# A change to a kernel

A Trainium2 kernel in Tile for eight cores. Each change is traced through the code before it is run; then its result is given, and at the end why.

## The inputs

From the reference program:

~~~python
kernel_name = 'mk_sandwich_d2_jaxref_r8_ad774d'
~~~

The reference program's inputs, by name, type and shape, before any split over the cores:

~~~text
L0_attn_hidden_states: bfloat16 [8, 256, 256]
L0_attn_w_qkv: bfloat16 [256, 768]
L0_attn_b_qkv: bfloat16 [768]
L0_attn_w_proj: bfloat16 [256, 256]
L0_attn_b_proj: bfloat16 [256]
L0_ffn_router_w: bfloat16 [256, 64]
L0_ffn_router_bias: bfloat16 [64]
L0_ffn_wg: bfloat16 [64, 256, 64]
L0_ffn_wu: bfloat16 [64, 256, 64]
L0_ffn_wd: bfloat16 [64, 64, 256]
L0_ffn_swg: bfloat16 [2, 256, 256]
L0_ffn_swu: bfloat16 [2, 256, 256]
L0_ffn_swd: bfloat16 [2, 256, 256]
L1_attn_W_in: bfloat16 [9248, 256]
L1_attn_conv_w: bfloat16 [512, 1, 4]
L1_attn_conv_b: bfloat16 [512]
L1_attn_A_log: bfloat16 [32]
L1_attn_D_param: bfloat16 [512]
L1_attn_dt_bias: bfloat16 [32]
L1_attn_W_out: bfloat16 [256, 512]
L1_ffn_W0: bfloat16 [1024, 256]
L1_ffn_bias0: bfloat16 [1024]
L1_ffn_W1: bfloat16 [256, 1024]
L1_ffn_bias1: bfloat16 [256]
~~~

## The kernel

This version passes the check below.

~~~python
import math
import numpy as np
import ml_dtypes
from concourse import mybir
import concourse.bass as bass
BF = mybir.dt.bfloat16
F32 = mybir.dt.float32
ACTF = mybir.ActivationFunctionType
ALU = mybir.AluOpType
AX = mybir.AxisListType
def input_shard_spec():
    return {"L0_attn_hidden_states": (("core_a", "core_b", "hbm"), None, None)}
def _consts():
    bf = ml_dtypes.bfloat16
    ident = np.eye(128, dtype=np.float32)
    q = np.arange(128)
    mask = np.where(q[None, :] <= q[:, None], 0.0, -1.0e30).astype(np.float32)
    rows = np.zeros((2, 1280), np.float32)
    rows[0, 0:256] = 1.0
    rows[1, 0:256] = np.arange(256)
    slopes = np.float32([2.0 ** (-0.5 * (i + 1)) for i in range(16)])
    for h in range(16):
        r = slopes[h]
        for s in range(3):
            v = np.float32(np.asarray(r, bf))
            rows[0, 256 + 32 * h + 17 + s] = v
            r = np.float32(r - v)
            rows[1, 768 + 32 * h + 17 + s] = 1.0
        rows[0, 768 + 32 * h + 16] = 1.0
    eh = np.zeros((128, 32), np.float32)
    for s in range(3):
        for h in range(32):
            eh[(0, 64, 96)[s] + h, h] = 1.0
    big = np.concatenate([ident, mask, eh], axis=1).astype(bf)
    rows = rows.astype(bf)
    tri = (q[:, None] <= q[None, :]).astype(np.float32)
    tri2 = (q[:, None] > q[None, :]).astype(np.float32)
    return big, rows, np.concatenate([tri, tri2], axis=1).astype(np.float32)
def kernel(tc, ins, outs):
    nc = tc.nc
    out = outs[0]
    PE, V, A, G = nc.tensor, nc.vector, nc.scalar, nc.gpsimd
    cb_np, row_np, tri_np = _consts()
    row_d = nc.inline_tensor(row_np, name="kconst_row")
    cb_d = nc.inline_tensor(cb_np, name="kconst_bf")
    tri_d = nc.inline_tensor(tri_np, name="kconst_f32")
    def bcast(ap1d, n):
        return bass.AP(tensor=ap1d.tensor, offset=ap1d.offset, ap=[[0, 128], [1, n]])
    from contextlib import ExitStack
    with ExitStack() as es:
        wp = es.enter_context(tc.tile_pool(name="wp", bufs=1))
        sp = es.enter_context(tc.tile_pool(name="sp", bufs=2))
        sm = es.enter_context(tc.tile_pool(name="sm", bufs=2))
        rot = es.enter_context(tc.tile_pool(name="rot", bufs=4))
        pw = es.enter_context(tc.tile_pool(name="pw", bufs=4, space=bass.MemoryType.PSUM))
        pp = es.enter_context(tc.tile_pool(name="pp", bufs=1, space=bass.MemoryType.PSUM))
        pa = es.enter_context(tc.tile_pool(name="pa", bufs=2, space=bass.MemoryType.PSUM))
        def wk(dt=F32):
            return pw.tile([128, 512 if dt == F32 else 1024], dt, name="wk", tag="wk")
        def pk(t, dt=F32):
            return pp.tile([128, 512 if dt == F32 else 1024], dt, name=f"pk{t}", tag=f"pk{t}")
        def acc():
            return pa.tile([128, 512], F32, name="acc", tag="acc")
        def warm(ps, n):
            for _ in range(n):
                PE.matmul(ps[:], ident, zer[:, 0:1].broadcast_to([128, 512]), start=True, stop=True, skip_group_check=True)
        x_in = ins["L0_attn_hidden_states"]
        cst = wp.tile([128, 288], BF, name="cst")
        rowc = wp.tile([128, 1280], BF, name="rowc")
        bA = wp.tile([128, 1024], BF, name="bA")
        wqkv = wp.tile([128, 2, 768], BF, name="wqkv")
        va = wp.tile([128, 2, 16, 17], BF, name="va")
        mhalf = wp.tile([128, 1], F32, name="mhalf")
        bB = wp.tile([128, 1824], BF, name="bB")
        zer = wp.tile([128, 272], BF, name="zer")
        wqp = wp.tile([128, 2, 16, 32], BF, name="wqp", tag="at_wqp")
        wkp = wp.tile([128, 2, 16, 32], BF, name="wkp", tag="at_wkp")
        npads = [wp.tile([128, 512], BF, name=f"npad{t}") for t in range(2)]
        xball = wp.tile([128, 2, 256], BF, name="xball")
        xb = [xball[:, t, :] for t in range(2)]
        nc.sync.dma_start(out=xball[:], in_=x_in[0].rearrange("(t p) n -> p t n", t=2))
        nc.sync.dma_start(out=wqkv[:], in_=ins["L0_attn_w_qkv"].rearrange("(k p) n -> p k n", k=2))
        G.memset(mhalf[:], -0.5)
        G.memset(rowc[:], 0.0)
        V.memset(wkp[:], 0.0)
        V.memset(bA[:], 0.0)
        V.memset(wqp[:], 0.0)
        A.dma_start(out=cst[:], in_=cb_d[:, :])
        nc.sync.dma_start(out=rowc[0:2, :], in_=row_d[:, :])
        nc.sync.dma_start(out=bA[0:1, 0:768], in_=ins["L0_attn_b_qkv"].rearrange("(o n) -> o n", o=1))
        nc.sync.dma_start(out=bA[0:1, 768:1024], in_=ins["L0_attn_b_proj"].rearrange("(o n) -> o n", o=1))
        A.preload_act_table_set("exp_and_others")
        V.memset(zer[:], 0.0)
        G.memset(bB[:], 0.0)
        ident, mask, eh = cst[:, 0:128], cst[:, 128:256], cst[:, 256:288]
        posrow, browq, browk = rowc[:, 0:256], rowc[:, 256:768], rowc[:, 768:1280]
        onesrow = rowc[:, 0:128]
        wproj = wp.tile([128, 2, 256], BF, name="wproj")
        nc.sync.dma_start(out=wproj[:], in_=ins["L0_attn_w_proj"].rearrange("(k p) n -> p k n", k=2))
        rw = wp.tile([128, 2, 64], BF, name="rw")
        nc.sync.dma_start(out=rw[:], in_=ins["L0_ffn_router_w"].rearrange("(p k) n -> p k n", k=2))
        rbias = wp.tile([128, 64], BF, name="rbias")
        nc.sync.dma_start(out=rbias[:], in_=bcast(ins["L0_ffn_router_bias"][:], 64))
        alog = wp.tile([128, 32], BF, name="alog")
        nc.sync.dma_start(out=alog[:], in_=bcast(ins["L1_attn_A_log"][:], 32))
        Win = ins["L1_attn_W_in"]
        cw = wp.tile([128, 512, 4], BF, name="cw")
        wvT = wp.tile([128, 2, 512], BF, name="wvT")
        nc.sync.dma_start(out=cw[:].rearrange("p a b -> p (a b)"), in_=bcast(ins["L1_attn_conv_w"][:, :, :].flatten(), 2048))
        nc.sync.dma_start_transpose(out=wvT[:], in_=Win[0:512, :])
        swg = wp.tile([128, 2, 2, 256], BF, name="swg")
        nc.sync.dma_start(out=swg[:], in_=ins["L0_ffn_swg"].rearrange("s (p k) f -> p s k f", k=2))
        swu = wp.tile([128, 2, 2, 256], BF, name="swu")
        nc.sync.dma_start(out=swu[:], in_=ins["L0_ffn_swu"].rearrange("s (p k) f -> p s k f", k=2))
        swd = wp.tile([128, 4, 256], BF, name="swd")
        nc.sync.dma_start(out=swd[:], in_=ins["L0_ffn_swd"].rearrange("s (m p) d -> p (s m) d", p=128))
        NCH = 8
        NTANH = 3
        wg, wu, wd = [], [], []
        for c in range(NCH):
            a = wp.tile([128, 8, 2, 64], BF, name=f"wg{c}")
            nc.sync.dma_start(out=a[:], in_=ins["L0_ffn_wg"][8 * c:8 * c + 8].rearrange("e (p k) f -> p e k f", k=2))
            b = wp.tile([128, 8, 2, 64], BF, name=f"wu{c}")
            nc.sync.dma_start(out=b[:], in_=ins["L0_ffn_wu"][8 * c:8 * c + 8].rearrange("e (p k) f -> p e k f", k=2))
            d = wp.tile([128, 4, 256], BF, name=f"wd{c}")
            nc.sync.dma_start(out=d[:], in_=ins["L0_ffn_wd"][8 * c:8 * c + 8].rearrange("(m e) f d -> (e f) m d", e=2))
            wg.append(a)
            wu.append(b)
            wd.append(d)
        tri = wp.tile([128, 256], F32, name="tri")
        nc.sync.dma_start(out=tri[:], in_=tri_d[:, :])
        Dbc = wp.tile([128, 512], BF, name="Dbc")
        nc.sync.dma_start(out=Dbc[:], in_=bcast(ins["L1_attn_D_param"][:], 512))
        for nm, o, n in (("L1_attn_conv_b", 0, 512), ("L1_attn_dt_bias", 512, 32), ("L1_ffn_bias0", 544, 1024), ("L1_ffn_bias1", 1568, 256)):
            nc.sync.dma_start(out=bB[0:1, o:o + n], in_=ins[nm].rearrange("(o n) -> o n", o=1))
        wgtT = wp.tile([128, 2, 512], BF, name="wgtT")
        nc.sync.dma_start_transpose(out=wgtT[:], in_=Win[512:1024, :])
        wdtT = wp.tile([128, 2, 32], BF, name="wdtT")
        nc.sync.dma_start_transpose(out=wdtT[:], in_=Win[9216:9248, :])
        wBT, wCT = [], []
        for c in range(4):
            a = wp.tile([128, 2, 1024], BF, name=f"wBT{c}", tag=f"wBTt{c}")
            nc.sync.dma_start_transpose(out=a[:], in_=Win[1024 + 1024 * c:2048 + 1024 * c, :])
            b = wp.tile([128, 2, 1024], BF, name=f"wCT{c}")
            nc.sync.dma_start_transpose(out=b[:], in_=Win[5120 + 1024 * c:6144 + 1024 * c, :])
            wBT.append(a)
            wCT.append(b)
        woT = wp.tile([128, 4, 256], BF, name="woT")
        nc.sync.dma_start_transpose(out=woT[:], in_=ins["L1_attn_W_out"][:, :])
        w0T = []
        w1T = []
        for k in range(2):
            a = wp.tile([128, 1, 1024], BF, name=f"w0T{k}")
            nc.sync.dma_start_transpose(out=a[:], in_=ins["L1_ffn_W0"][:, 128 * k:128 * k + 128])
            w0T.append(a[:, 0, :])
            a = wp.tile([128, 4, 256], BF, name=f"w1T{k}")
            nc.sync.dma_start_transpose(out=a[:], in_=ins["L1_ffn_W1"][:, 512 * k:512 * k + 512])
            w1T.append(a)
        qT = wp.tile([128, 4, 256], BF, name="qT", tag="at_qT")
        kT = wp.tile([128, 4, 256], BF, name="kT", tag="at_kT")
        def rstd(mv):
            rs = sm.tile([128, 1], F32, name="rs", tag="rs", bufs=4)
            ve = sm.tile([128, 1], F32, name="ve", tag="ve", bufs=4)
            V.tensor_scalar(ve[:], mv[:, 1:2], 1e-5, None, op0=ALU.add)
            G.tensor_tensor(rs[:], ve[:], mhalf[:], op=ALU.pow)
            return rs
        def stats(src):
            st = sm.tile([128, 6], F32, name="st", tag="st", bufs=4)
            V.bn_stats(out=st[:], in_=src)
            mv = sm.tile([128, 2], F32, name="mv", tag="mv", bufs=4)
            V.bn_aggr(out=mv[:], in_=st[:])
            return mv, rstd(mv)
        def norm(src, dst):
            mv, rs = stats(src)
            V.tensor_scalar(dst, src, mv[:, 0:1], rs[:], op0=ALU.subtract, op1=ALU.mult)
        def post(y, xold, name):
            mv, rs = stats(y)
            tmp = sp.tile([128, 256], F32, name="lnt", tag="lnt")
            V.tensor_scalar(tmp[:], y, mv[:, 0:1], None, op0=ALU.subtract)
            xn = sp.tile([128, 256], F32, name=name, tag="x2" if name == "x2" else "x13")
            V.scalar_tensor_tensor(xn[:], tmp[:], rs[:], xold, op0=ALU.mult, op1=ALU.add)
            return xn
        def transT(t, src_aps, dst, eng, ps=None):
            ps = pk(t, BF) if ps is None else ps
            n = len(src_aps)
            for i, s in enumerate(src_aps):
                PE.transpose(ps[:, 128 * i:128 * i + 128], s, ident)
            o = ps[:, 0:128 * n].rearrange("p (k n) -> p k n", k=n)
            if eng is A:
                A.copy(dst, o)
            else:
                V.tensor_copy(dst, o)
        def v4(ps):
            return ps[:].rearrange("p (a b) -> p a b", a=4)
        wj = wp.tile([128, 4, 2, 512], BF, name="wj")
        aexp = wp.tile([128, 32], F32, name="aexp")
        def attn(t):
            T = slice(128 * t, 128 * t + 128)
            def banks(diag, lhs, rhs):
                bks = [wk() for _ in range(4)]
                if diag:
                    for i in range(4):
                        PE.matmul(v4(bks[i]), lhs, rhs.rearrange("p (o n) -> p o n", o=1).broadcast_to([128, 4, 128]), start=True, stop=True)
                return bks
            if t == 0:
                b1 = banks(True, ident, mask)
            xn = sp.tile([128, 256], BF, name="xn1", tag="xn", bufs=3)
            mv, rs = stats(xb[t])
            yield
            V.tensor_scalar(xn[:], xb[t], mv[:, 0:1], rs[:], op0=ALU.subtract, op1=ALU.mult)
            xT = sp.tile([128, 2, 128], BF, name="x1T", tag="xT", bufs=4)
            transT(t, [xn[:, 0:128], xn[:, 128:256]], xT[:], V)
            yield
            def vproj():
                ps = pk(1 - t)
                for k in range(2):
                    PE.matmul(ps[:, 0:256], xT[:, k, :], wqkv[:, k, 512:768], start=(k == 0), stop=False)
                PE.matmul(ps[:, 0:256], onesrow, bA[:, 512:768], start=False, stop=True)
                A.copy(va[:, t, :, 0:16], ps[:, 0:256].rearrange("p (h d) -> p h d", h=16))
            for (w, br, dst) in ((wkp, browk, kT), (wqp, browq, qT)):
                ps = pk(0 if w is wkp else 1)
                for m in range(4):
                    o = ps[:, 128 * m:128 * m + 128]
                    for k in range(2):
                        PE.matmul(o, w[:, k, 4 * m:4 * m + 4, :], xT[:, k, :], start=(k == 0), stop=False)
                    PE.matmul(o, br[:, 128 * m:128 * m + 128], posrow[:, T], start=False, stop=True)
                A.copy(dst[:, :, T], v4(ps))
                if t == 1 and w is wqp:
                    vproj()
                yield
            mx = []
            blocks = [(kt, i) for kt in range(t + 1) for i in range(4)]
            bks = {}
            def score(n):
                kt, i = blocks[n]
                K = slice(128 * kt, 128 * kt + 128)
                if t == 0:
                    bk = b1[i]
                else:
                    bk = pk(i % 2)
                    if kt == t:
                        warm(bk, 1 if i in (0, 1) else 0)
                        PE.matmul(v4(bk), ident, mask.rearrange("p (o n) -> p o n", o=1).broadcast_to([128, 4, 128]), start=True, stop=True)
                for m in range(4):
                    R = slice(32 * i, 32 * i + 32)
                    PE.matmul(bk[:, 128 * m:128 * m + 128], qT[R, m, T], kT[R, m, K], start=(kt != t), stop=True, skip_group_check=True)
                bks[n] = bk
            def reduce(n):
                kt, i = blocks[n]
                if i == 0:
                    mx.append(sm.tile([128, 4, 4], F32, name="nm", tag="nm"))
                V.tensor_reduce(mx[kt][:, :, i], v4(bks.pop(n)), axis=AX.X, op=ALU.max, negate=True)
            if t == 0:
                for n in range(4):
                    score(n)
                    reduce(n)
                yield
                vproj()
                yield
            else:
                score(0)
                yield
                for n in range(8):
                    if n < 7:
                        score(n + 1)
                    reduce(n)
                    yield
            if t == 0:
                b2 = banks(True, mask, ident)
            npad = npads[t]
            dst = npad[:].rearrange("p (a b) -> p a b", a=16)[:, :, 16]
            if t == 0:
                V.tensor_copy(dst, mx[0][:].rearrange("p a b -> p (a b)"))
            else:
                V.tensor_tensor(dst, mx[0][:].rearrange("p a b -> p (a b)"), mx[1][:].rearrange("p a b -> p (a b)"), op=ALU.min)
            yield
            if t == 1:
                b2 = banks(True, mask, ident)
            ps = pa.tile([128, 1024], BF, name="npT", tag="acc") if t == 0 else pk(1, BF)
            for m in range(4):
                PE.transpose(ps[:, 128 * m:128 * m + 128], npad[:, 128 * m:128 * m + 128], ident)
            q2 = sp.tile([128, 4, 128], BF, name="q2", tag="w1k", bufs=4)
            V.tensor_tensor(q2[:], qT[:, :, T], ps[:, 0:512].rearrange("p (a b) -> p a b", a=4), op=ALU.add)
            yield
            av = acc()
            PE.matmul(av[:, 0:272], ident, zer[:], start=True, stop=True, skip_group_check=True)
            blocks2 = [(kt, i) for kt in range(t, -1, -1) for i in range(4)]
            n = len(blocks2)
            ps_ = {}
            for idx in range(n + 4):
                if idx < n:
                    kt, i = blocks2[idx]
                    K = slice(128 * kt, 128 * kt + 128)
                    bk = b2[i] if kt == t else wk()
                    for m in range(4):
                        R = slice(32 * i, 32 * i + 32)
                        PE.matmul(bk[:, 128 * m:128 * m + 128], kT[R, m, K], q2[R, m, :], start=(kt != t), stop=True, skip_group_check=True)
                    p = rot.tile([128, 4, 128], BF, name="P", tag="P", bufs=5)
                    A.activation(p[:], v4(bk), ACTF.Exp)
                    ps_[idx] = p
                if idx >= 4:
                    kt, i = blocks2[idx - 4]
                    p = ps_.pop(idx - 4)
                    for m in range(4):
                        h = 4 * m + i
                        PE.matmul(av[:, 17 * h:17 * h + 17], p[:, m, :], va[:, kt, h, :], start=False, stop=True, skip_group_check=True)
                if t == 1 and idx == 3:
                    warm(pk(1), 4)
                if t == 1 and idx == 5:
                    warm(pk(1), 2)
                if idx in ((0, 1, 2, 3, 5) if t == 0 else (3, 5, 7)):
                    yield
            yield
            av3 = av[:, 0:272].rearrange("p (h d) -> p h d", h=16)
            ri = sm.tile([128, 16], F32, name="ri", tag="ri")
            V.reciprocal(ri[:], av3[:, :, 16])
            at = sp.tile([128, 256], BF, name="at", tag="at")
            V.tensor_tensor(at[:].rearrange("p (h d) -> p h d", h=16), av3[:, :, 0:16], ri[:].rearrange("p (h o) -> p h o", o=1).broadcast_to([128, 16, 16]), op=ALU.mult)
            yield
            if t == 1:
                warm(pk(1), 2)
            aT = sp.tile([128, 2, 128], BF, name="aT", tag="xT", bufs=4)
            transT(t, [at[:, 0:128], at[:, 128:256]], aT[:], V, wk(BF) if t == 0 else pk(1, BF))
            yield
            y = pk(t)
            for k in range(2):
                PE.matmul(y[:, 0:256], aT[:, k, :], wproj[:, k, :], start=(k == 0), stop=False)
            PE.matmul(y[:, 0:256], onesrow, bA[:, 768:1024], start=False, stop=True)
            mv, rs = stats(y[:, 0:256])
            tmp = sp.tile([128, 256], F32, name="lnt", tag="lnt")
            V.tensor_scalar(tmp[:], y[:, 0:256], mv[:, 0:1], None, op0=ALU.subtract)
            yield
            xn = sp.tile([128, 256], F32, name="x1", tag="x13")
            V.scalar_tensor_tensor(xn[:], tmp[:], rs[:], xb[t], op0=ALU.mult, op1=ALU.add)
            X1[t] = xn
            yield
        def moe(t):
            x1 = X1[t]
            xn = sp.tile([128, 256], BF, name="xn2", tag="xn", bufs=3)
            mv, rs = stats(x1[:])
            if t == 1:
                yield
            V.tensor_scalar(xn[:], x1[:], mv[:, 0:1], rs[:], op0=ALU.subtract, op1=ALU.mult)
            xn_k = xn[:].rearrange("p (n k) -> p k n", k=2)
            xT = sp.tile([128, 2, 128], BF, name="x2T", tag="xT", bufs=4)
            transT(t, [xn_k[:, 0, :], xn_k[:, 1, :]], xT[:], V)
            yield
            lg = pk(t)
            for k in range(2):
                PE.matmul(lg[:, 0:64], xT[:, k, :], rw[:, k, :], start=(k == 0), stop=(k == 1))
            sel = sm.tile([128, 64], F32, name="sel", tag="sel")
            V.tensor_tensor(sel[:], lg[:, 0:64], rbias[:], op=ALU.add)
            m8 = sm.tile([128, 8], F32, name="m8", tag="m8")
            V.max(m8[:], sel[:])
            nmx = sm.tile([128, 1], F32, name="nmx", tag="nmx")
            V.tensor_reduce(nmx[:], lg[:, 0:64], axis=AX.X, op=ALU.max, negate=True)
            ee = sm.tile([128, 64], F32, name="ee", tag="ee")
            A.activation(ee[:], lg[:, 0:64], ACTF.Exp, bias=nmx[:])
            em = sm.tile([128, 64], F32, name="em", tag="em")
            ssum = sm.tile([128, 1], F32, name="ssum", tag="ssum")
            V.scalar_tensor_tensor(em[:], sel[:], m8[:, 3:4], ee[:], op0=ALU.is_ge, op1=ALU.mult, accum_out=ssum[:])
            rsum = sm.tile([128, 1], F32, name="rsum", tag="rsum")
            V.reciprocal(rsum[:], ssum[:])
            cmb = sm.tile([128, 64], F32, name="cmb", tag="cmb")
            V.tensor_scalar(cmb[:], em[:], rsum[:], None, op0=ALU.mult)
            yield
            y = acc()
            order = [NCH] + list(range(NCH))
            hs = {}
            for ci in range(NCH + 2):
                if ci <= NCH:
                    c = order[ci]
                    g, u = wk(), wk()
                    for (ps, w, sw) in ((g, wg, swg), (u, wu, swu)):
                        for k in range(2):
                            rhs = w[c][:, :, k, :] if c < NCH else sw[:, :, k, :]
                            PE.matmul(ps[:], xT[:, k, :], rhs, start=(k == 0), stop=(k == 1))
                    sg = rot.tile([128, 512], BF, name="sg", tag="ra0")
                    gu = rot.tile([128, 512], BF, name="gu", tag="rb")
                    if t == 0 and ci < NTANH:
                        th = rot.tile([128, 512], F32, name="th", tag="th", bufs=1)
                        A.activation(th[:], g[:], ACTF.Tanh, scale=0.5)
                        yield
                        V.scalar_tensor_tensor(sg[:], th[:], 1.0, g[:], op0=ALU.add, op1=ALU.mult)
                        V.scalar_tensor_tensor(gu[:], sg[:], 0.5, u[:], op0=ALU.mult, op1=ALU.mult)
                    else:
                        A.activation(sg[:], g[:], ACTF.Silu)
                        V.tensor_tensor(gu[:], sg[:], u[:], op=ALU.mult)
                    if c < NCH:
                        h = rot.tile([128, 512], BF, name="h", tag="rc")
                        G.tensor_tensor(h[:].rearrange("p (e f) -> p e f", e=8), gu[:].rearrange("p (e f) -> p e f", e=8), cmb[:, 8 * c:8 * c + 8].rearrange("p (e o) -> p e o", o=1).broadcast_to([128, 8, 64]), op=ALU.mult)
                    else:
                        h = gu
                    hs[ci] = h
                if ci > 0:
                    c = order[ci - 1]
                    h = hs.pop(ci - 1)
                    hT = rot.tile([128, 4, 128], BF, name="hT", tag="P", bufs=5)
                    transT(t, [h[:, 128 * j:128 * j + 128] for j in range(4)], hT[:], A if ci % 2 or (t == 0 and ci <= NTANH) else V, wk(BF) if t == 0 and ci < NTANH else None)
                    for j in range(4):
                        rhs = wd[c][:, j, :] if c < NCH else swd[:, j, :]
                        PE.matmul(y[:, 0:256], hT[:, j, :], rhs, start=(ci == 1 and j == 0), stop=(ci == NCH + 1 and j == 3))
                yield
            X2[t] = post(y[:, 0:256], x1[:], "x2")
            yield
        x3T = wp.tile([128, 2, 259], BF, name="x3T")
        BT0 = [wp.tile([128, 8, 128], BF, name=f"BT0_{i}", tag=f"at_{n}") for i, n in enumerate(("wqp", "wkp", "qT", "kT"))]
        mst = {}
        c3s = [wp.tile([128, 128], BF, name=f"c3_{t}") for t in range(2)]
        def mamba(t):
            x2 = X2[t]
            xn = sp.tile([128, 256], BF, name="xn3", tag="xn", bufs=3)
            norm(x2[:], xn[:])
            o0 = 3 + 128 * t
            transT(t, [xn[:, 0:128], xn[:, 128:256]], x3T[:, :, o0:o0 + 128], V)
            xt = [x3T[:, k, o0:o0 + 128] for k in range(2)]
            yield
            dps = pk(t)
            for k in range(2):
                PE.matmul(dps[:, 0:32], xt[k], wdtT[:, k, :], start=(k == 0), stop=False)
            PE.matmul(dps[:, 0:32], onesrow, bB[:, 512:544], start=False, stop=True)
            z = sm.tile([128, 32], F32, name="z", tag="z")
            V.tensor_copy(z[:], dps[:, 0:32])
            vps = pk(t)
            for j in range(4):
                for k in range(2):
                    PE.matmul(vps[:], x3T[:, k, 128 * t + j:128 * t + j + 128], wj[:, j, k, :], start=(j == 0 and k == 0), stop=False)
            PE.matmul(vps[:], onesrow, bB[:, 0:512], start=False, stop=True)
            yield
            gps = wk()
            for k in range(2):
                PE.matmul(gps[:], xt[k], wgtT[:, k, :], start=(k == 0), stop=(k == 1))
            val = sp.tile([128, 512], BF, name="val", tag="val")
            gate = sp.tile([128, 512], BF, name="gate", tag="gate")
            for (ps, dst) in ((vps, val), (gps, gate)):
                if t == 0:
                    A.activation(dst[:], ps[:], ACTF.Silu)
                else:
                    xm = rot.tile([128, 512], F32, name="xm", tag="th", bufs=1)
                    V.tensor_scalar(xm[:], ps[:], -80.0, None, op0=ALU.max)
                    A.activation(xm[:], xm[:], ACTF.Exp, scale=-1.0)
                    A.activation(xm[:], xm[:], ACTF.Ln, bias=1.0)
                    A.activation(xm[:], xm[:], ACTF.Exp, scale=-1.0)
                    V.tensor_tensor(dst[:], ps[:], xm[:], op=ALU.mult)
            ab = sm.tile([128, 32], F32, name="ab", tag="ab")
            A.activation(ab[:], z[:], ACTF.Abs)
            yield
            stt = {}
            def proj(g):
                c, o = g // 2, 512 * (g % 2)
                bp, cp = wk(), wk()
                for (ps, w) in ((bp, wBT), (cp, wCT)):
                    for j in range(4):
                        for k in range(2):
                            PE.matmul(ps[:, 128 * j:128 * j + 128], w[c][:, k, o + 128 * j:o + 128 * j + 128], xt[k], start=(k == 0), stop=(k == 1))
                if t == 0:
                    BT = BT0[g // 2][:, 4 * (g % 2):4 * (g % 2) + 4, :]
                else:
                    BT = rot.tile([128, 4, 128], BF, name="BT", tag="BT", bufs=3)[:]
                A.copy(BT, v4(bp))
                CT = rot.tile([128, 4, 128], BF, name="CT", tag=f"ra{t}", bufs=4 - t)
                A.copy(CT[:], v4(cp))
                stt[g] = (BT, CT)
            if t == 0:
                A.preload_act_table_set("natural_log_exp_and_others")
            e1 = sm.tile([128, 32], F32, name="e1", tag="e1")
            A.activation(e1[:], ab[:], ACTF.Exp, scale=-1.0)
            proj(0)
            l1 = sm.tile([128, 32], F32, name="l1", tag="l1")
            A.activation(l1[:], e1[:], ACTF.Ln, bias=1.0)
            dt = sm.tile([128, 32], F32, name="dt", tag="dt")
            V.scalar_tensor_tensor(dt[:], z[:], 0.0, l1[:], op0=ALU.max, op1=ALU.add)
            ld = sm.tile([128, 4, 32], F32, name="ld", tag="ld")
            V.scalar_tensor_tensor(ld[:], dt[:].rearrange("p (o h) -> p o h", o=1).broadcast_to([128, 4, 32]), -1.0, aexp[:].rearrange("p (o h) -> p o h", o=1).broadcast_to([128, 4, 32]), op0=ALU.mult, op1=ALU.mult)
            cps = pk(t)
            PE.matmul(cps[:, 128:256], ld[:].rearrange("p a h -> p (a h)"), tri[:, 0:128], start=True, stop=True)
            PE.matmul(cps[:, 0:32], tri[:, 0:128], ld[:, 0, :], start=True, stop=True)
            PE.matmul(cps[:, 32:64], tri[:, 128:256], ld[:, 0, :], start=True, stop=True)
            c3 = c3s[t]
            V.tensor_copy(c3[:], cps[:, 128:256])
            r1 = sm.tile([128, 128], F32, name="r1", tag="r1", bufs=1)
            V.tensor_tensor(r1[64:128, :], cps[64:128, 128:256], c3[64:128, :], op=ALU.subtract)
            cum = sm.tile([128, 64], F32, name="cum", tag="cum")
            V.tensor_copy(cum[:], cps[:, 0:64])
            V.tensor_copy(c3[64:128, :], r1[64:128, :])
            V.tensor_tensor(c3[96:128, :], r1[96:128, :], c3[96:128, :], op=ALU.subtract)
            yield
            cms = {}
            def cmask(g):
                cm = rot.tile([128, 4, 128], F32, name="cm", tag="cm", bufs=2)
                G.affine_select(cm[:], cum[:, 4 * g:4 * g + 4].rearrange("p (h o) -> p h o", o=1).broadcast_to([128, 4, 128]), [[0, 4], [1, 128]], ALU.is_ge, 1.0e30, base=0, channel_multiplier=-1)
                cms[g] = cm
            if t == 0:
                cmask(0)
            proj(1)
            dv = sp.tile([128, 512], BF, name="dv", tag="w1k", bufs=4)
            G.tensor_tensor(dv[:], val[:], Dbc[:], op=ALU.mult)
            if t == 0:
                cmask(1)
                es0 = sm.tile([128, 32], F32, name="es0", tag="es0")
                A.activation(es0[:], cum[:, 32:64], ACTF.Exp)
                vs = wp.tile([128, 512], BF, name="vs")
                V.tensor_tensor(vs[:].rearrange("p (h d) -> p h d", h=32), val[:].rearrange("p (h d) -> p h d", h=32), es0[:].rearrange("p (h o) -> p h o", o=1).broadcast_to([128, 32, 16]), op=ALU.mult)
                mst["vs"] = vs
            else:
                ec = sm.tile([128, 32], F32, name="ec", tag="ec")
                A.activation(ec[:], cum[:, 0:32], ACTF.Exp)
                ge = sp.tile([128, 512], BF, name="ge", tag="ge", bufs=1)
                G.tensor_tensor(ge[:].rearrange("p (h d) -> p h d", h=32), gate[:].rearrange("p (h d) -> p h d", h=32), ec[:].rearrange("p (h o) -> p h o", o=1).broadcast_to([128, 32, 16]), op=ALU.mult)
            yield
            if t == 1:
                cmask(0)
                cmask(1)
            Y = acc()
            PE.matmul(Y[:], ident, dv[:], start=True, stop=True, skip_group_check=True)
            if t == 1:
                Yo = acc()
                PE.matmul(Yo[:], ident, zer[:, 0:1].broadcast_to([128, 512]), start=True, stop=True, skip_group_check=True)
            Ls = {}
            yTs = []
            parts = ((0, 256), (256, 128), (384, 128))
            ygs = {}
            def part(q):
                c0, w = parts[q]
                C = slice(c0, c0 + w)
                yg = sp.tile([128, 256], BF, name="yg", tag="yg")
                if t == 0:
                    V.tensor_tensor(yg[:, 0:w], Y[:, C], gate[:, C], op=ALU.mult)
                else:
                    y1 = sp.tile([128, 256], F32, name="y1", tag="y1", bufs=1)
                    V.tensor_tensor(y1[:, 0:w], Yo[:, C], ge[:, C], op=ALU.mult)
                    y2 = sp.tile([128, 256], F32, name="y2", tag="y2", bufs=1)
                    V.tensor_tensor(y2[:, 0:w], Y[:, C], gate[:, C], op=ALU.mult)
                    V.tensor_tensor(yg[:, 0:w], y1[:, 0:w], y2[:, 0:w], op=ALU.add)
                ygs[q] = yg
            def partT(q):
                n = parts[q][1] // 128
                yg = ygs.pop(q)
                yT = sp.tile([128, 2, 128], BF, name="yT", tag="yT", bufs=4)
                transT(t, [yg[:, 128 * i:128 * i + 128] for i in range(n)], yT[:, 0:n, :], V, wk(BF))
                yTs.extend(yT[:, i, :] for i in range(n))
            for gi in range(9):
                if gi < 8:
                    g = gi
                    db = pk(t)
                    for j in range(4):
                        h = 4 * g + j
                        PE.matmul(db[:, 128 * j:128 * j + 128], eh[:, h:h + 1].broadcast_to([128, 128]), c3[:], start=True, stop=True)
                    df = rot.tile([128, 4, 128], F32, name="df", tag="df", bufs=2)
                    V.tensor_tensor(df[:], v4(db), cms.pop(g)[:], op=ALU.subtract)
                    if g + 2 < 8:
                        cmask(g + 2)
                    L = rot.tile([128, 4, 128], BF, name="L", tag="rb")
                    A.activation(L[:], df[:], ACTF.Exp)
                    Ls[g] = L
                if gi > 0:
                    g = gi - 1
                    BT, CT = stt.pop(g)
                    L = Ls.pop(g)
                    cbp = wk()
                    for j in range(4):
                        PE.matmul(cbp[:, 128 * j:128 * j + 128], BT[:, j, :], CT[:, j, :], start=True, stop=True)
                    M = rot.tile([128, 4, 128], BF, name="M", tag="P", bufs=5)
                    V.tensor_tensor(M[:], v4(cbp), L[:], op=ALU.mult)
                    if t == 1:
                        cop = wk()
                        for j in range(4):
                            PE.matmul(cop[:, 128 * j:128 * j + 128], BT0[g // 2][:, 4 * (g % 2) + j, :], CT[:, j, :], start=True, stop=True)
                        Mo = rot.tile([128, 4, 128], BF, name="Mo", tag="rc")
                        if g % 2 == 1:
                            A.copy(Mo[:], v4(cop))
                        else:
                            V.tensor_copy(Mo[:], v4(cop))
                    for j in range(4):
                        h = 4 * g + j
                        PE.matmul(Y[:, 16 * h:16 * h + 16], M[:, j, :], val[:, 16 * h:16 * h + 16], start=False, stop=True, skip_group_check=True)
                    if t == 1:
                        for j in range(4):
                            h = 4 * g + j
                            PE.matmul(Yo[:, 16 * h:16 * h + 16], Mo[:, j, :], mst["vs"][:, 16 * h:16 * h + 16], start=False, stop=True, skip_group_check=True)
                if gi + 2 < 8:
                    proj(gi + 2)
                if gi >= 7:
                    partT(gi - 7)
                if gi in (6, 7):
                    part(gi - 6)
                yield
            part(2)
            partT(2)
            yo = pk(t)
            for i in range(4):
                PE.matmul(yo[:, 0:256], yTs[i], woT[:, i, :], start=(i == 0), stop=(i == 3))
            X3[t] = post(yo[:, 0:256], x2[:], "x3")
            yield
        every = [wp.tile([128, 8, 256], BF, name=f"every{t}", tag=f"wBTt{t}") for t in range(2)]
        mine = wp.tile([128, 2, 256], BF, name="mine")
        def ffn(t):
            x3 = X3[t]
            xn = sp.tile([128, 256], BF, name="xn4", tag="xn", bufs=3)
            norm(x3[:], xn[:])
            xT = sp.tile([128, 2, 128], BF, name="x4T", tag="xT", bufs=4)
            transT(t, [xn[:, 0:128], xn[:, 128:256]], xT[:], V)
            hT = []
            yield
            for g in range(2):
                ps = wk()
                for j in range(4):
                    n = 4 * g + j
                    o = ps[:, 128 * j:128 * j + 128]
                    for k in range(2):
                        PE.matmul(o, w0T[k][:, 128 * n:128 * n + 128], xT[:, k, :], start=(k == 0), stop=False)
                    PE.matmul(o, bB[:, 544 + 128 * n:544 + 128 * n + 128], onesrow, start=False, stop=True)
                hh = rot.tile([128, 4, 128], BF, name="hT", tag="P", bufs=5)
                A.activation(hh[:], v4(ps), ACTF.Gelu)
                hT.append(hh)
                yield
            y = pk(t)
            for n in range(8):
                PE.matmul(y[:, 0:256], hT[n // 4][:, n % 4, :], w1T[n // 4][:, n % 4, :], start=(n == 0), stop=False)
            PE.matmul(y[:, 0:256], onesrow, bB[:, 1568:1824], start=False, stop=True)
            if t == 0:
                warm(wk(), 6)
            yield
            mv, rs = stats(y[:, 0:256])
            tmp = sp.tile([128, 256], F32, name="lnt", tag="lnt")
            V.tensor_scalar(tmp[:], y[:, 0:256], mv[:, 0:1], None, op0=ALU.subtract)
            V.scalar_tensor_tensor(mine[:, t, :], tmp[:], rs[:], x3[:], op0=ALU.mult, op1=ALU.add)
            yield
        X1, X2, X3 = {}, {}, {}
        def run(g, n=1000):
            for _ in range(n):
                if next(g, "end") == "end":
                    return
        gens = {"a": [attn(0), attn(1)], "m": [moe(0), moe(1)], "s": [mamba(0), mamba(1)], "f": [ffn(0), ffn(1)]}
        def go(spec):
            for w in spec.split():
                run(gens[w[0]]["AB".index(w[1])], int(w[2:] or 1))
        ET = mybir.EngineType
        with tc.manual_schedule(engines={ET.Activation, ET.Pool, ET.DVE}):
            go("aA1 aB1 aA1")
            for k in range(2):
                V.tensor_copy(wkp[:, k, :, 0:16], wqkv[:, k, 256:512].rearrange("p (h d) -> p h d", h=16))
                A.mul(wqp[:, k, :, 0:16], wqkv[:, k, 0:256].rearrange("p (h d) -> p h d", h=16), 1.0 / 16.0)
            V.tensor_copy(browk[0:1].rearrange("p (h c) -> p h c", h=16)[:, :, 0:16], bA[0:1, 256:512].rearrange("p (h d) -> p h d", h=16))
            A.mul(browq[0:1].rearrange("p (h c) -> p h c", h=16)[:, :, 0:16], bA[0:1, 0:256].rearrange("p (h d) -> p h d", h=16), 1.0 / 16.0)
            G.memset(va[:], 1.0)
            for t in range(2):
                G.memset(npads[t][:], 0.0)
            G.memset(x3T[:, :, 0:3], 0.0)
            A.activation(aexp[:], alog[:], ACTF.Exp)
            go("aB1 aA2 aB1")
            for j in range(4):
                for k in range(2):
                    G.tensor_tensor(wj[:, j, k, :], wvT[:, k, :], cw[:, :, j], op=ALU.mult)
        with tc.manual_schedule(engines={ET.Activation, ET.Pool, ET.DVE, ET.PE}):
            go("aA1 aB1 aA1 aB1 aA1 aB1 aA1 aB1 aA2 aB1 aA2 aB1 aA1 aB1 aA1 aA1 aB1 aA1 aB1 aB1 aB1 aA1 aB1 aA1 aB1 mA1 aB1")
            go("mA1 aB1 mA1 aB3 mA1 aB1 mA1 aB1 mB1 mA1 mA1 mB1 mB1 mA1 mB1")
        with tc.manual_schedule(engines={ET.Activation}):
            go("mA1 mB1 mA1 mB1 mA1 mB1 mA1 mB1 mA1 mB1 mA1 mB1 mA2 sA1 mB9 sA3")
        go("sA1 sB1 sA1 sB1 sA2 sB1 sA1 sB1 sA1 sB1 sA4 sB1 sA1 sB2 fA1 sB4")
        with tc.manual_schedule(engines={ET.Activation}):
            go("sB1")
        with tc.manual_schedule(engines={ET.Activation, ET.DVE, ET.PE}):
            go("sB1 fA1 sB1 fA2 fB1 fA9 fB9")
        with tc.collective(replica_groups=[list(range(8))], shared_outs=[every[0][:], every[1][:]], sems=2) as cc:
            s0, s1 = cc.sems
            for t, s in ((0, s0), (1, s1)):
                cc.remote_dma_broadcast_einops(every[t][:], mine[:, t], remote_sem=s, repeat="R p f -> S p R f")
            for t, s in ((0, s0), (1, s1)):
                cc.wait_inc(s, 16, acquire=[every[t][:]])
        for t in range(2):
            nc.sync.dma_start(out=out[:, 128 * t:128 * t + 128, :].rearrange("r p f -> p r f"), in_=every[t][:])
~~~

## The check

Each version is built for the chip and then run in the instruction-level simulator with its race detector on. The run must end, and the outputs must be finite and agree with the reference within bounds. A version can fail by a data race, a semaphore race, a deadlock, NaN or inf, wrong values, a read of memory that it has not written, or a refusal by the build. The simulator fills memory that was never written with NaN and refuses most reads of bytes that still belong to an earlier tile. Tile gives a tile its slot at its first write; tiles of one tag take their slots in the order in which the code first writes them, while other ready work may be reordered; a deadlock over slots is found when the kernel is built.

## Change 1, to the kernel above

~~~diff
--- before.py
+++ after.py
@@ -513,9 +513,7 @@
                 cmask(1)
             Y = acc()
             PE.matmul(Y[:], ident, dv[:], start=True, stop=True, skip_group_check=True)
-            if t == 1:
-                Yo = acc()
-                PE.matmul(Yo[:], ident, zer[:, 0:1].broadcast_to([128, 512]), start=True, stop=True, skip_group_check=True)
+            Mos = []
             Ls = {}
             yTs = []
             parts = ((0, 256), (256, 128), (384, 128))
@@ -567,14 +565,19 @@
                         for j in range(4):
                             PE.matmul(cop[:, 128 * j:128 * j + 128], BT0[g // 2][:, 4 * (g % 2) + j, :], CT[:, j, :], start=True, stop=True)
                         Mo = rot.tile([128, 4, 128], BF, name="Mo", tag="rc")
-                        if g % 2 == 1:
+                        Mos.append((g, Mo))
+                        if g % 2 == 1 or g == 6:
                             A.copy(Mo[:], v4(cop))
                         else:
                             V.tensor_copy(Mo[:], v4(cop))
                     for j in range(4):
                         h = 4 * g + j
                         PE.matmul(Y[:, 16 * h:16 * h + 16], M[:, j, :], val[:, 16 * h:16 * h + 16], start=False, stop=True, skip_group_check=True)
-                    if t == 1:
+                    if t == 1 and gi == 3:
+                        Yo = acc()
+                        PE.matmul(Yo[:], ident, zer[:, 0:1].broadcast_to([128, 512]), start=True, stop=True, skip_group_check=True)
+                    while t == 1 and gi >= 3 and Mos:
+                        g, Mo = Mos.pop(0)
                         for j in range(4):
                             h = 4 * g + j
                             PE.matmul(Yo[:, 16 * h:16 * h + 16], Mo[:, j, :], mst["vs"][:, 16 * h:16 * h + 16], start=False, stop=True, skip_group_check=True)
@@ -657,7 +660,7 @@
             go("mA1 aB1 mA1 aB3 mA1 aB1 mA1 aB1 mB1 mA1 mA1 mB1 mB1 mA1 mB1")
         with tc.manual_schedule(engines={ET.Activation}):
             go("mA1 mB1 mA1 mB1 mA1 mB1 mA1 mB1 mA1 mB1 mA1 mB1 mA2 sA1 mB9 sA3")
-        go("sA1 sB1 sA1 sB1 sA2 sB1 sA1 sB1 sA1 sB1 sA4 sB1 sA1 sB2 fA1 sB4")
+        go("sA1 sB1 sA1 sB1 sA2 sB1 sA1 sB1 sA1 sB1 sA1 sB1 sA1 sB1 sA1 sB1 sA2 sB1 fA1 sB3")
         with tc.manual_schedule(engines={ET.Activation}):
             go("sB1")
         with tc.manual_schedule(engines={ET.Activation, ET.DVE, ET.PE}):
~~~

### Trace

1. The hunks in diff order.
 - Hunk 1 removes, for t == 1, the early `Yo = acc()` and its zeroing matmul from segment 6 of `mamba(1)`. It adds the Python list `Mos = []`. The tag touched is "acc" (PSUM, 2 slots).
 - Hunk 2a appends `(g, Mo)` to `Mos` (tag "rc", 4 slots) and moves the g == 6 copy of `cop` from Vector to Scalar.
 - Hunk 2b creates and zeroes `Yo` at gi == 3, then drains `Mos` through the `Yo` matmuls.
 - Hunk 3 rewrites one `go` string, interleaving `mamba(0)` (sA) and `mamba(1)` (sB) more finely. Every tag the two share is touched: "cm" (2 slots), "df" (2), "rb" (4), "P" (5), "wk" (4), "acc" (2), "yg", "yT" and others.

2. Is the `Yo` arithmetic still complete? At gi = 1 and gi = 2, t == 1 appends Mo0 and Mo1 and drains nothing. At gi = 3, g = 2: Mo2 is appended, `Yo` is zeroed over all 512 columns with start=True, and the loop drains g = 0, 1, 2. At gi = 4 it drains g = 3, and at gi = 8 it drains g = 7. That makes eight groups of four heads of 16 columns, 512 columns in all. `part(0)` at gi == 6 reads columns 0..255 (g 0..3), when g up to 5 is written. `part(1)` at gi == 7 reads 256..383 (g 4, 5), when g up to 6 is written. `part(2)` follows gi = 8. The readers find every column written.

3. Does rebinding `g` and `Mo` in the `while` hurt anything? After the loop come `proj(gi + 2)`, `partT(gi - 7)` and `part(gi - 6)`, which all use gi, and the next trip sets g again. For t == 0, `while t == 1 and ...` is false, and `Mos.append` sits under `if t == 1:`. This closes.

4. Are there enough "rc" slots for the backlog? At most Mo0, Mo1 and Mo2 are held, and `rot` has bufs=4. The earlier "rc" tiles are the moe `h` tiles, whose last transposes lie in moe code before these segments. The backlog fits.

5. Is the Scalar copy at g == 6 legal? `A.copy(Mo[:], v4(cop))` reads fp32 PSUM and writes bf16 SBUF, the form already used for odd g. By the Trainium skill's PSUM page, ScalarE may read PSUM. Legal.

6. Segment bookkeeping for hunk 3. The yields of `mamba` are: 1 after transT, 2 after `vps`, 3 after `ab`, 4 after `c3`, 5 after `vs`/`ge`, 6..14 for gi 0..8, and 15 after `post`. Earlier strings run sA1 and sA3, so A stands at 4 and B at 0. The new string gives:
 A5 B1 A6 B2 A7 A8 B3 A9 B4 A10 B5 A11 B6 A12 B7 A13 B8 A14 A15 B9 fA B10 B11 B12.
 The old string gave ... A10 B5 A11 A12 A13 A14 B6 A15 B7 B8 fA B9..B12. Totals agree (A15, B12), so later strings start at the same places.

7. "acc" under the new order: Y of A is created in A6, Y of B in B6, and `Yo` in B9. The two Y tiles take the two slots, once moe(1)'s `y` has been read by its `post`. `Yo` needs Y of A released. Its last read is `part(2)` in A15, which now precedes B9 in code. This ordering is easier than before.

8. What stands in the "cm" slots when B6 begins? The lines are `cm = rot.tile(..., tag="cm", bufs=2)` and, inside gi < 8, `V.tensor_tensor(df[:], v4(db), cms.pop(g)[:], ...)` followed by `if g + 2 < 8: cmask(g + 2)`.
 - A5 makes cmA0 and cmA1.
 - A6 (gi 0) reads cmA0 and makes cmA2.
 - A10 (gi 4) reads cmA4 and makes cmA6.
 - A11 (gi 5) reads cmA5 and makes cmA7.
 After A11 the two slots hold cmA6 and cmA7. Their only readers are the `df` writes of A12 (gi 6) and A13 (gi 7).

9. B6 opens with `if t == 1: cmask(0); cmask(1)`, so cmB0 is the next "cm" tile in code order. It needs the slot of cmA6, which is free only after dfA6 has been computed in A12. In the old order B6 followed A14, where cmA6 and cmA7 had both been consumed. Can the scheduler cover this by reordering? This `go` is outside any `manual_schedule`, so Vector could otherwise run A12's work ahead of B6's.

10. The "df" tag answers that question. `df = rot.tile([128, 4, 128], F32, name="df", tag="df", bufs=2)` is one tag shared by both generators. Code order of first writes is now dfA5 (A11), dfB0 (B6), dfA6 (A12), dfB1 (B7), dfA7 (A13). Tiles of one tag are first written in code order, so dfA6 cannot be written before dfB0. The needs are then:
 - dfB0 reads cmB0, so it waits for cmB0's `affine_select`.
 - cmB0 waits for a "cm" slot, the earliest being cmA6's.
 - cmA6 is released by its reader, the instruction that writes dfA6.
 - dfA6 waits its turn behind dfB0 on tag "df".
 The chain closes on itself. Taking cmA7's slot instead does not help, because dfA7 comes after dfA6 and dfB0 too.

11. Does a spare "df" slot break it? No: the block is the order of first writes, and dfB0 cannot start at all without its mask. Pool offers no way round either, since cmB0 has no slot.

12. Remaining shared tags, briefly. `yT` (4 slots): A makes three in A14 and A15, and B's first comes in B14, so they fit. `pk(t)` is distinct per t. "BT" belongs to t = 1 only, and CT uses ra0 or ra1 by t. Nothing here fails earlier than the cycle.

13. Weighing. The `Yo` postponement is sound: columns, slots and engine legality all close. The new interleave is not. It asks for cmB0 while cmA6 and cmA7 fill both "cm" slots, and puts dfB0 ahead of dfA6 on the shared "df" tag. The cycle cmB0 → dfA6 → dfB0 → cmB0 holds on every schedule that respects tag order. The forecast is a slot deadlock, found when the kernel is built.

Verdict before the run: it deadlocks (chance of passing: 4 in 100).

### Result

The version deadlocked.

~~~text
concourse.bass_interp.DeadlockException: Deadlock detected!
Tile cm_1692 (needed by I-1693, InstTensorScalarAffineSelect from kernel.py::491) is waiting for a slot of tag 'cm' (without tag= or offset=, a tile's tag is its name) of pool 'rot' (bufs=2); all of that tag's slots are held by cm_1581, cm_1654.
Tile pk1_1759 (needed by I-1760, InstMatmult from kernel.py::546) is waiting for a slot of tag 'pk1' (without tag= or offset=, a tile's tag is its name) of pool 'pp' (bufs=1); all of that tag's slots are held by pk1_1702.
Tile pk0_1812 (needed by I-1813, InstMatmult from kernel.py::546) is waiting for a slot of tag 'pk0' (without tag= or offset=, a tile's tag is its name) of pool 'pp' (bufs=1); all of that tag's slots are held by pk0_1737.
Tile acc_1961 (needed by I-1962, InstMatmult from kernel.py::578) is waiting for a slot of tag 'acc' (without tag= or offset=, a tile's tag is its name) of pool 'pa' (bufs=2); all of that tag's slots are held by acc_1327, acc_1700.
If the tiles on a line above must be live at the same time, raise bufs= for their tag or give some of them another tag.
Core 0, ins I-1697, InstTensorScalarAffineSelect from kernel.py::491 deadlocked waiting for instruction I-1693, InstTensorScalarAffineSelect from kernel.py::491 to start in instruction I-1697
Core 0, ins I-1708, InstTensorTensor from kernel.py::548 deadlocked waiting for instruction I-1693, InstTensorScalarAffineSelect from kernel.py::491 to complete in instruction I-1708
Core 0, ins I-1710, InstTensorScalarAffineSelect from kernel.py::491 deadlocked waiting for instruction I-1697, InstTensorScalarAffineSelect from kernel.py::491 to start in instruction I-1710
Core 0, ins I-1714, InstActivation from kernel.py::552 deadlocked waiting for instruction I-1708, InstTensorTensor from kernel.py::548 to complete in instruction I-1714
[cut]
~~~

## Trying a fix

Steps 8 to 10 found it: `cm_1692` is cmB0, and `cm_1581` and `cm_1654` are cmA6 and cmA7. I-1708 is dfB0, stuck behind I-1693. The repair must place B6 after A13, the last "cm" reader of `mamba(0)`; no extra memory is then needed.

~~~diff
--- before.py
+++ after.py
@@ -661,5 +661,5 @@
         with tc.manual_schedule(engines={ET.Activation}):
             go("mA1 mB1 mA1 mB1 mA1 mB1 mA1 mB1 mA1 mB1 mA1 mB1 mA2 sA1 mB9 sA3")
-        go("sA1 sB1 sA1 sB1 sA2 sB1 sA1 sB1 sA1 sB1 sA1 sB1 sA1 sB1 sA1 sB1 sA2 sB1 fA1 sB3")
+        go("sA1 sB1 sA1 sB1 sA2 sB1 sA1 sB1 sA1 sB1 sA3 sB1 sA1 sB1 sA1 sB2 fA1 sB3")
         with tc.manual_schedule(engines={ET.Activation}):
             go("sB1")
~~~

The order becomes A10 B5 A11 A12 A13 B6 A14 B7 A15 B8 B9 fA B10 to B12, with the totals unchanged. Both "cm" slots are consumed before cmB0 and cmB1, and A15 frees an "acc" slot before `Yo` in B9. "rc" holds at most three waiting tiles, and "df", "rb", "yg" and "yT" are read before their slots run out in code order. No space is added, so the remaining risk is an unseen fault in the postponed `Yo`. Chance of passing: 90 in 100.

The patched version passed the check.

The pass confirms that the new order removes the slot cycle and that the postponed `Yo` passes; nothing ran on a chip. The patch cures the fault for the check. It gives up part of the finer interleave: B6 no longer stands before A12 and A13. "The repair must place B6 after A13" is too strong: by the tag rule, B6 after A12 already lets cmB0 take cmA6's slot.

## Why change 1 failed

Tiles of one tag are first written in code order, a rule that comes from the check's text, so free time on Vector cannot move A's `df` of gi = 6 ahead of B's first. A "cm" slot is given back only by the `df` subtraction that reads it. In the passing kernel `sA4` ran `mamba(0)` through A14 before B6, so masks 6 and 7 already had their readers ahead in code.

On a chip. The build stops while the instructions are being ordered, so no program exists and nothing reaches a chip.

The trace in hindsight. Steps 8 to 10 decided it. Step 12 is false in its `yT` count: "A makes three in A14 and A15" and "B's first comes in B14". `partT` runs from gi = 7, so A makes them in A13, A14 and A15, and B's first comes in B13; the finding is unaffected. The failing result confirms the full "cm" slots, and the patched version's pass agrees with the cycle. The "df" link in step 10 rests on the stated tag rule and is not named in the printed lines, though the "pk0" line shows that A's `df` of gi = 6 had not run.

To carry over. When a change interleaves two generators more finely, list for each tag they share which tiles hold its slots at each switch. Then check that the reader which frees a slot is not queued, for instance through another shared tag, behind work that needs the tile waiting for that slot.
